# A change to a kernel

A Trainium2 kernel in raw Bass. Each change is traced through the code before it is run; then its result is given, and at the end why.

## The inputs

From the reference program:

~~~python
kernel_name = 'mk_dlrm_tower_d1_rec_r8_8b07ad'
~~~

The reference program's inputs, by name, type and shape:

~~~text
dense_ctx: float32 [2048, 16]
ids: int32 [2048, 39]
tbl_0: float32 [12500, 16]
tbl_1: float32 [1250, 16]
tbl_2: float32 [125000, 16]
tbl_3: float32 [1000, 16]
tbl_4: float32 [125000, 16]
tbl_5: float32 [12500, 16]
tbl_6: float32 [12500, 16]
tbl_7: float32 [1250, 16]
tbl_8: float32 [1250, 16]
tbl_9: float32 [1000, 16]
tbl_10: float32 [1000, 16]
tbl_11: float32 [1000, 16]
tbl_12: float32 [1000, 16]
tbl_13: float32 [1250, 16]
tbl_14: float32 [1250, 16]
tbl_15: float32 [1000, 16]
tbl_16: float32 [125000, 16]
tbl_17: float32 [12500, 16]
tbl_18: float32 [1250, 16]
tbl_19: float32 [1250, 16]
tbl_20: float32 [12500, 16]
tbl_21: float32 [125000, 16]
tbl_22: float32 [125000, 16]
tbl_23: float32 [1000, 16]
tbl_24: float32 [1250, 16]
tbl_25: float32 [1000, 16]
tbl_26: float32 [1000, 16]
tbl_27: float32 [1000, 16]
tbl_28: float32 [1000, 16]
tbl_29: float32 [12500, 16]
tbl_30: float32 [12500, 16]
tbl_31: float32 [1000, 16]
tbl_32: float32 [1000, 16]
tbl_33: float32 [12500, 16]
tbl_34: float32 [125000, 16]
tbl_35: float32 [125000, 16]
tbl_36: float32 [1250, 16]
tbl_37: float32 [1000, 16]
tbl_38: float32 [125000, 16]
W_top1: float32 [272, 512]
b_top1: float32 [512]
W_top2: float32 [512, 256]
b_top2: float32 [256]
W_top3: float32 [256, 1]
L0_rec_w0: float32 [39, 39, 128]
L0_rec_w1: float32 [39, 64, 128]
L0_rec_w2: float32 [39, 64, 128]
L0_rec_b0: float32 [128]
L0_rec_b1: float32 [128]
L0_rec_b2: float32 [128]
~~~

## The kernel

This version passes the check below.

~~~python
import concourse.bass as bass
from concourse import mybir
from contextlib import ExitStack
F32 = mybir.dt.float32
I32 = mybir.dt.int32
F32R = mybir.dt.float32r
ALU = mybir.AluOpType
ACT = mybir.ActivationFunctionType
AXIS = mybir.AxisListType
B, F, D, P = 2048, 39, 16, 128
S = 128
HALF = S // 2
GROUPS = B // P
CHUNKS = 4
CB = P // CHUNKS
N = CB * D
DIAG = 3
T0 = 7
R0 = DIAG * F
R0_LAST = 2 * F
TX = 20
WRAP = 20
RING = 6
SL0, SLX = (T0 + 1) // 2, TX // 2
SLC = SL0 + 2 * SLX
COLS = B * D
HALF_SLOT = 2
SPLIT_SLOTS = (1, 4, 7)
SPLIT_RING = 2
assert all(b - a >= RING for a, b in zip(SPLIT_SLOTS, SPLIT_SLOTS[SPLIT_RING:]))
SLOT_TILES = [(2 * k, 2 * k + 1) for k in range(SLX - 1)]
SLOT_TILES.insert(HALF_SLOT, (TX - 2, TX - 1))
SPLIT_TILES = [t for k in SPLIT_SLOTS for t in SLOT_TILES[k]]
PLAIN_TILES = [t for t in range(TX - 1) if t not in SPLIT_TILES]
SPLITS = len(SPLIT_TILES) + 1
ROUNDED_SLOTS = sorted((HALF_SLOT,) + SPLIT_SLOTS)
ROUNDED = len(ROUNDED_SLOTS)
EARLY = sum(k < RING for k in ROUNDED_SLOTS)
SUB_LAG = 2
X0_DIAG_DMAS, X0_PAIRS_DMAS, ST_DMAS = 2 * DIAG, 3, 4
RAW_DMAS, WEIGHT_DMAS, TOP_DMAS = 4, 8, 6
H1, H2, DENSE = 512, 256, 16
NB = 512
def top_order():
    steps = []
    for n in range(B // NB + 1):
        if n < B // NB:
            steps += [("h1", n, m) for m in range(H1 // P)]
        if n > 0:
            steps += [("h2", n - 1, m) for m in range(H2 // P)] + [("y", n - 1, 0)]
    return steps
TOP_ORDER = top_order()
TOP_STEPS = len(TOP_ORDER)
def last_h1(n):
    return TOP_ORDER.index(("h1", n, H1 // P - 1)) + 1
def build(nc, tables, ids, dense_t, w0f, w0s, w1, w2, b0, b1, b2, wt1, bt1, wt2, bt2, wt3, out):
    xt = nc.dram_tensor("x0_transposed", [F + WRAP, COLS], F32, kind="Internal").ap()
    ctx = ExitStack()
    with ctx:
        def sb(name, shape, dt=F32):
            return ctx.enter_context(nc.sbuf_tensor(name, shape, dt))
        def ps(name):
            return ctx.enter_context(nc.psum_tensor(name, [P, N], F32))
        def sem(name):
            return ctx.enter_context(nc.semaphore(name))
        x0_pairs = [sb(f"x0_pairs{i}", [P, TX, N]) for i in range(2)]
        x0_diag = sb("x0_diag", [P, T0 + 1, N])
        prod = sb("prod", [P, RING, 2, N])
        prod_hi = sb("prod_hi", [P, SPLIT_RING, 2, N], F32R)
        prod_lo = sb("prod_lo", [P, SPLIT_RING, 2, N], F32R)
        half_parts = sb("half_parts", [P, N], F32R)
        xk1 = sb("xk1", [P, N])
        xk2 = sb("xk2", [P, N])
        direct01 = sb("direct01", [P, N])
        direct2 = sb("direct2", [P, N])
        logit01 = sb("logit01", [P, B])
        logit2 = sb("logit2", [P, CB + B])
        idx = sb("idx", [P, F], I32)
        emb = sb("emb", [P, F * D])
        stage = sb("stage", [P, CHUNKS, D // 2, CB])
        ident = sb("ident", [P, P])
        w0_sb = sb("w0_sb", [P, T0, S])
        w_plain = [sb(f"w{n}_plain", [P, len(PLAIN_TILES), S]) for n in (1, 2)]
        w_hi = [sb(f"w{n}_hi", [P, SPLITS, S], F32R) for n in (1, 2)]
        w_lo = [sb(f"w{n}_lo", [P, SPLITS, S], F32R) for n in (1, 2)]
        wt3_sb = sb("wt3_sb", [P, H2 // P])
        b0_sb = sb("b0_sb", [P, 1])
        b1_sb = sb("b1_sb", [P, 1])
        b2_sb = sb("b2_sb", [P, 1])
        bt1_sb = sb("bt1_sb", [P, H1 // P])
        bt2_sb = sb("bt2_sb", [P, H2 // P])
        w0_swapped = x0_pairs[1][0:R0, 0:2, :].rearrange("p a n -> p (a n)")[:, 0:T0 * S]
        w_raw = [x0_pairs[1][:, 2 + 2 * i:4 + 2 * i, :].rearrange("p a n -> p (a n)")[:, 0:SPLITS * S]
                 for i in range(2)]
        def top_part(first, n):
            return x0_pairs[0][:, first:first + n, :].rearrange("p a n -> p (a n)")
        wt1a_sb, wt1b_sb, wt1c_sb = top_part(0, 1), top_part(1, 1), top_part(2, 1)[0:DENSE]
        wt2_sb = top_part(3, 2).rearrange("p (t n) -> p t n", n=H2)
        dense_sb = top_part(5, 4)[0:DENSE]
        h2_sb = top_part(9, 4).rearrange("p (i m n) -> p i m n", i=2, n=NB)
        y_sb = top_part(13, 4)[0:1]
        h1_sb = x0_diag[:].rearrange("p (i m) n -> p i m n", i=2)
        z = [ps("z0"), ps("z1"), ps("z2")]
        turned = [ps("turned0"), ps("turned1")]
        top = z + [ps("top0"), ps("top1"), ps("top2")]
        swapped_in = sem("swapped_in")
        raw_in = sem("raw_in")
        w0_summed = sem("w0_summed")
        w_hi_ready = sem("w_hi_ready")
        w_split = sem("w_split")
        weights_in = sem("weights_in")
        top_weights_in = sem("top_weights_in")
        ident_zero = sem("ident_zero")
        ident_ready = sem("ident_ready")
        idx_in = sem("idx_in")
        gather_started = sem("gather_started")
        gathered = sem("gathered")
        turned_ready = sem("turned_ready")
        stage_ready = sem("stage_ready")
        xt_stored = sem("xt_stored")
        x0_diag_in = sem("x0_diag_in")
        x0_pairs_in = [sem(f"x0_pairs_in{i}") for i in range(2)]
        prod_ready = sem("prod_ready")
        hi_ready = sem("hi_ready")
        lo_ready = sem("lo_ready")
        slot_free = sem("slot_free")
        xk_ready = [sem("xk1_ready"), sem("xk2_ready")]
        direct01_ready = sem("direct01_ready")
        direct2_ready = sem("direct2_ready")
        summed01 = sem("summed01")
        summed2 = sem("summed2")
        h_ready = sem("h_ready")
        h_relu = sem("h_relu")
        y_stored = sem("y_stored")
        block = ctx.enter_context(nc.Block())
        @block.sync
        def _(sp):
            sp.dma_start(w0_swapped, w0s).then_inc(swapped_in, 16)
            sp.dma_start(w0_sb[0:R0].rearrange("p t s -> p (t s)"), w0f).then_inc(swapped_in, 16)
            plain = len(PLAIN_TILES)
            for n, w in enumerate((w1, w2)):
                raw = w_raw[n].rearrange("p (t s) -> p t s", s=S)
                sp.dma_start(raw[:, 0:SPLITS - 1], w[:, plain:plain + SPLITS - 1]).then_inc(raw_in, 16)
                sp.dma_start(raw[:, SPLITS - 1], w[:, TX - 1]).then_inc(raw_in, 16)
            loads = [(w_plain[0][:], w1[:, 0:plain]), (w_plain[1][:], w2[:, 0:plain]),
                     (b0_sb[:], b0), (b1_sb[:], b1), (b2_sb[:], b2),
                     (bt1_sb[:], bt1), (bt2_sb[:], bt2), (wt3_sb[:], wt3)]
            assert len(loads) == WEIGHT_DMAS
            for dst, src in loads:
                sp.dma_start(dst, src).then_inc(weights_in, 16)
            slots_done = sp.alloc_register("slots_done")
            def ahead(value):
                return value if isinstance(value, int) else sp.snap(value)
            def store_group(bt):
                first = ahead(bt * (P * D))
                sp.wait_ge(stage_ready, 2 * (bt + 1))
                cols = xt[:, bass.ds(first, P * D)].rearrange(
                    "f (c e n) -> f c e n", c=CHUNKS, e=2)
                for half in range(2):
                    src = stage[half:2 * F:2].rearrange("p c d b -> p c (d b)")
                    sp.dma_start(cols[0:F, :, half, :], src).then_inc(xt_stored, 16)
                    sp.dma_start(cols[F:F + WRAP, :, half, :], src[0:WRAP]).then_inc(xt_stored, 16)
            def load_chunk(bt, c):
                first = ahead(bt * (P * D) + c * N)
                slots = (bt * CHUNKS + c) * SLC - SLC + SL0 + 1
                if not isinstance(bt, int):
                    sp.reg_mov(slots_done, slots)
                    slots = slots_done
                if c == 0:
                    sp.wait_ge(xt_stored, 16 * ST_DMAS * (bt + 1))
                if not (isinstance(bt, int) and bt == c == 0):
                    sp.wait_ge(prod_ready, slots)
                chunk = xt[:, bass.ds(first, N)]
                for i in range(DIAG):
                    rows = slice(i * F, (i + 1) * F)
                    shifted = bass.AP(tensor=chunk.tensor, offset=chunk[i:i + F].offset,
                                      ap=[[COLS, F], [DIAG * COLS, T0], [1, N]])
                    sp.dma_start(x0_diag[rows, 0:T0, :], shifted).then_inc(x0_diag_in, 16)
                    sp.dma_start(x0_diag[rows, T0, :], chunk[0:F]).then_inc(x0_diag_in, 16)
                buf, loaded = x0_pairs[c % 2], x0_pairs_in[c % 2]
                for half in range(2):
                    src = chunk[half:half + F - 1].rearrange("(t two) n -> t two n", two=2)[:, 0, :]
                    sp.dma_start(buf[half * HALF:(half + 1) * HALF, 0:TX - 1, :],
                                 src.partition_broadcast(HALF)).then_inc(loaded, 16)
                src = chunk[F - 1:F].rearrange("o n -> (o n)")
                sp.dma_start(buf[:, TX - 1, :], src.partition_broadcast(P)).then_inc(loaded, 16)
            def load_top():
                sp.wait_ge(prod_ready, (GROUPS * CHUNKS - 1) * SLC + SL0 + 1)
                loads = [
                    (wt1a_sb[0:HALF], wt1[HALF:P]), (wt1a_sb[HALF:P], wt1[0:HALF]),
                    (wt1b_sb, wt1[P:2 * P]), (wt1c_sb, wt1[2 * P:2 * P + DENSE]),
                    (wt2_sb, wt2.rearrange("(t p) n -> p t n", p=P)), (dense_sb, dense_t),
                ]
                assert len(loads) == TOP_DMAS
                for dst, src in loads:
                    sp.dma_start(dst, src).then_inc(top_weights_in, 16)
            store_group(0)
            sp.wait_ge(w0_summed, 1)
            sp.wait_ge(w_split, 2)
            load_chunk(0, 0)
            def group(bt, last):
                for c in range(CHUNKS):
                    if c == 2 and not last:
                        store_group(bt + 1)
                    if c < CHUNKS - 1:
                        load_chunk(bt, c + 1)
                    elif not last:
                        load_chunk(bt + 1, 0)
                    else:
                        load_top()
            with sp.Fori(0, GROUPS - 1) as bt:
                group(bt, False)
            group(GROUPS - 1, True)
            sp.wait_ge(h_relu, TOP_STEPS)
            sp.dma_start(out, y_sb).then_inc(y_stored, 16)
            sp.wait_ge(y_stored, 16)
        @block.gpsimd
        def _(pool):
            nc.gpsimd.memset(ident[:], 0.0).then_inc(ident_zero, 1)
            pool.wait_ge(ident_zero, 1)
            nc.gpsimd.affine_select(out=ident[:], in_=ident[:], compare_op=ALU.not_equal, fill=1.0,
                                    base=0, pattern=[[-1, P]], channel_multiplier=1
                                    ).then_inc(ident_ready, 1)
            def gather(bt, first):
                if not first:
                    pool.wait_ge(gathered, 16 * F * bt)
                    pool.sem_inc(gather_started, 1)
                pool.dma_start(idx[:], ids[bass.ds(bt * P, P), :]).then_inc(idx_in, 16)
                pool.wait_ge(idx_in, 16 * (bt + 1))
                if not first:
                    pool.wait_ge(turned_ready, 2 * bt)
                pool.sem_inc(gather_started, 1)
                for f in range(F):
                    nc.gpsimd.indirect_dma_start(
                        out=emb[:, f * D:(f + 1) * D], out_offset=None, in_=tables[f],
                        in_offset=bass.IndirectOffsetOnAxis(ap=idx[:, f:f + 1], axis=0),
                    ).then_inc(gathered, 16)
            gather(0, True)
            with pool.Fori(1, GROUPS) as bt:
                gather(bt, False)
        @block.vector
        def _(dve):
            nc.vector.memset(z[2][:], 0.0).then_inc(summed2, 1)
            dve.sem_inc(slot_free, RING)
            dve.wait_ge(swapped_in, 32)
            w0 = w0_sb[0:R0].rearrange("p t s -> p (t s)")
            nc.vector.tensor_tensor(w0, w0, w0_swapped, ALU.add).then_inc(w0_summed, 1)
            for n in range(2):
                dve.wait_ge(w_hi_ready, n + 1)
                nc.vector.tensor_tensor(w_lo[n][:].rearrange("p t s -> p (t s)"), w_raw[n],
                                        w_hi[n][:].bitcast(F32).rearrange("p t s -> p (t s)"),
                                        ALU.subtract).then_inc(w_split, 1)
            def product(slot, pos, a, xk):
                rows, n = a.shape[0], a.shape[1]
                dve.wait_ge(slot_free, slot + 1)
                nc.vector.tensor_tensor(prod[0:rows, pos % RING, 0:n, :], a,
                                        xk.unsqueeze(1).broadcast_to([rows, n, N]),
                                        ALU.mult).then_inc(prod_ready, 1)
            def layer0(slot, pos, chunk):
                dve.wait_ge(x0_diag_in, 16 * X0_DIAG_DMAS * (chunk + 1))
                for k in range(SL0):
                    n = min(2, T0 - 2 * k)
                    product(slot + k, pos + k, x0_diag[0:R0, 2 * k:2 * k + n, :],
                            x0_diag[0:R0, T0, :])
            def low_parts(k, pos, split, layer, chunk):
                dve.wait_ge(hi_ready, (chunk * 2 + layer - 1) * ROUNDED + ROUNDED_SLOTS.index(k) + 1)
                held = prod[:, pos % RING]
                if k == HALF_SLOT:
                    nc.vector.tensor_tensor(half_parts[HALF:P], held[HALF:P, 1, :],
                                            half_parts[HALF:P].bitcast(F32),
                                            ALU.subtract).then_inc(lo_ready, 1)
                else:
                    nc.vector.tensor_tensor(prod_lo[:, split % SPLIT_RING], held,
                                            prod_hi[:, split % SPLIT_RING].bitcast(F32),
                                            ALU.subtract).then_inc(lo_ready, 1)
            def layer(n, slot, pos, split, copies, xk, chunk, sums_at, sums):
                for k in range(SLX + SUB_LAG):
                    if k < SLX:
                        t = SLOT_TILES[k][0]
                        product(slot + k, pos + k, copies[:, t:t + 2, :], xk[:])
                    if k - SUB_LAG in ROUNDED_SLOTS:
                        low_parts(k - SUB_LAG, pos + k - SUB_LAG, split, n, chunk)
                        split += k - SUB_LAG in SPLIT_SLOTS
                    if k == sums_at:
                        sums()
                return split
            def sum01(chunk):
                dve.wait_ge(direct01_ready, 2 * chunk + 2)
                nc.vector.tensor_reduce(logit01[:, bass.ds(chunk * CB, CB)],
                                        direct01[:].rearrange("p (d b) -> p b d", b=CB),
                                        AXIS.X, ALU.add).then_inc(summed01, 1)
            def sum2(chunk):
                dve.wait_ge(direct2_ready, chunk + 1)
                nc.vector.tensor_reduce(logit2[:, bass.ds(chunk * CB, CB)],
                                        direct2[:].rearrange("p (d b) -> p b d", b=CB),
                                        AXIS.X, ALU.add).then_inc(summed2, 1)
            layer0(0, 0, 0)
            def group(bt, last):
                split = 0
                for c in range(CHUNKS):
                    chunk = bt * CHUNKS + c
                    slot, pos = SL0 + chunk * SLC, SL0 + c * SLC
                    copies = x0_pairs[c % 2]
                    dve.wait_ge(x0_pairs_in[c % 2],
                                16 * X0_PAIRS_DMAS * (bt * (CHUNKS // 2) + c // 2 + 1))
                    dve.wait_ge(xk_ready[0], chunk + 1)
                    split = layer(1, slot, pos, split, copies, xk1, chunk, 8, lambda: sum2(chunk))
                    slot, pos = slot + SLX, pos + SLX
                    if not (last and c == CHUNKS - 1):
                        layer0(slot, pos, chunk + 1)
                        slot, pos = slot + SL0, pos + SL0
                    dve.wait_ge(xk_ready[1], chunk + 1)
                    split = layer(2, slot, pos, split, copies, xk2, chunk, 3, lambda: sum01(chunk))
            with dve.Fori(0, GROUPS - 1) as bt:
                group(bt, False)
            group(GROUPS - 1, True)
            sum2(GROUPS * CHUNKS)
        @block.scalar
        def _(act):
            def fill_stage(bt):
                if not (isinstance(bt, int) and bt == 0):
                    act.wait_ge(xt_stored, 16 * ST_DMAS * bt)
                for q in range(2):
                    act.wait_ge(turned_ready, 2 * bt + q + 1)
                    nc.scalar.copy(stage[0:2 * F, :, 4 * q:4 * q + 4, :].rearrange("p c d b -> p d c b"),
                                   turned[q][0:2 * F].rearrange("p (d c b) -> p d c b", d=4, c=CHUNKS)
                                   ).then_inc(stage_ready, 1)
            def round_slots(slots, slot, pos, split):
                for k in slots:
                    act.wait_ge(prod_ready, slot + k + 1)
                    held = prod[:, (pos + k) % RING]
                    if k == HALF_SLOT:
                        nc.scalar.copy(half_parts[:], held[:, 1, :]).then_inc(hi_ready, 1)
                    else:
                        nc.scalar.copy(prod_hi[:, split % SPLIT_RING], held).then_inc(hi_ready, 1)
                        split += 1
                return split
            def hand_on(layer, xk, b, slots):
                act.wait_ge(slot_free, RING + slots)
                nc.scalar.activation(xk[0:HALF], z[layer][0:HALF], ACT.Relu, bias=b[0:HALF])
                nc.scalar.activation(xk[HALF:P], z[layer][0:HALF], ACT.Relu, bias=b[0:HALF]
                                     ).then_inc(xk_ready[layer], 1)
            def direct_0():
                nc.scalar.activation(direct01[HALF:P], z[0][HALF:P], ACT.Relu, bias=b0_sb[HALF:P]
                                     ).then_inc(direct01_ready, 1)
            def direct_2(chunk, slots):
                act.wait_ge(slot_free, RING + slots)
                act.wait_ge(summed2, chunk + 1)
                nc.scalar.activation(direct2[:], z[2][:], ACT.Relu, bias=b2_sb[:]
                                     ).then_inc(direct2_ready, 1)
            act.wait_ge(raw_in, 16 * RAW_DMAS)
            for n in range(2):
                nc.scalar.copy(w_hi[n][:].rearrange("p t s -> p (t s)"), w_raw[n]
                               ).then_inc(w_hi_ready, 1)
            act.wait_ge(weights_in, 16 * WEIGHT_DMAS)
            fill_stage(0)
            hand_on(0, xk1, b0_sb, SL0)
            direct_0()
            def group(bt, last):
                split = 0
                for c in range(CHUNKS):
                    chunk = bt * CHUNKS + c
                    slot, pos = SL0 + chunk * SLC, SL0 + c * SLC
                    split = round_slots(ROUNDED_SLOTS[:EARLY], slot, pos, split)
                    direct_2(chunk, slot)
                    split = round_slots(ROUNDED_SLOTS[EARLY:], slot, pos, split)
                    slot, pos = slot + SLX, pos + SLX
                    hand_on(1, xk2, b1_sb, slot)
                    nc.scalar.activation(direct01[0:HALF], z[1][HALF:P], ACT.Relu, bias=b1_sb[HALF:P]
                                         ).then_inc(direct01_ready, 1)
                    if c == 1 and not last:
                        fill_stage(bt + 1)
                    if last and c == CHUNKS - 1:
                        split = round_slots(ROUNDED_SLOTS, slot, pos, split)
                    else:
                        slot, pos = slot + SL0, pos + SL0
                        split = round_slots(ROUNDED_SLOTS[:EARLY], slot, pos, split)
                        hand_on(0, xk1, b0_sb, slot)
                        act.wait_ge(summed01, chunk + 1)
                        direct_0()
                        split = round_slots(ROUNDED_SLOTS[EARLY:], slot, pos, split)
            with act.Fori(0, GROUPS - 1) as bt:
                group(bt, False)
            group(GROUPS - 1, True)
            direct_2(GROUPS * CHUNKS, SLC * CHUNKS * GROUPS)
            for step, (kind, n, m) in enumerate(TOP_ORDER):
                act.wait_ge(h_ready, step + 1)
                acc = top[step % len(top)]
                if kind == "h1":
                    nc.scalar.activation(h1_sb[:, n % 2, m, :], acc[:], ACT.Relu,
                                         bias=bt1_sb[:, m:m + 1]).then_inc(h_relu, 1)
                elif kind == "h2":
                    nc.scalar.activation(h2_sb[:, n % 2, m, :], acc[:], ACT.Relu,
                                         bias=bt2_sb[:, m:m + 1]).then_inc(h_relu, 1)
                else:
                    nc.scalar.copy(y_sb[:, n * NB:(n + 1) * NB], acc[0:1, :]).then_inc(h_relu, 1)
        @block.tensor
        def _(pe):
            def transpose_group(bt):
                pe.wait_ge(gathered, 16 * F * (bt + 1))
                if not (isinstance(bt, int) and bt == 0):
                    pe.wait_ge(stage_ready, 2 * bt)
                for d in range(D // 2):
                    ins = nc.tensor.transpose(turned[d // 4][0:2 * F, d % 4 * P:(d % 4 + 1) * P],
                                              emb[:, d:F * D:D // 2], ident[:])
                    if d % 4 == 3:
                        ins.then_inc(turned_ready, 1)
            def layer0(slot, pos):
                for k in range(SL0):
                    pe.wait_ge(prod_ready, slot + k + 1)
                    for t in range(2 * k, min(2 * k + 2, T0)):
                        rows = R0_LAST if t == T0 - 1 else R0
                        ins = nc.tensor.matmul(z[0][:], w0_sb[0:rows, t, :],
                                               prod[0:rows, (pos + k) % RING, t % 2, :],
                                               start=(t == 0), stop=(t == T0 - 1))
                    ins.then_inc(slot_free, 1)
            def layer(n, slot, pos, split, chunk):
                whole, hi, lo = w_plain[n - 1], w_hi[n - 1], w_lo[n - 1]
                for k in range(SLX):
                    held = prod[:, (pos + k) % RING]
                    if k in ROUNDED_SLOTS:
                        pe.wait_ge(lo_ready, (chunk * 2 + n - 1) * ROUNDED + ROUNDED_SLOTS.index(k) + 1)
                    else:
                        pe.wait_ge(prod_ready, slot + k + 1)
                    terms = []
                    for place, t in enumerate(SLOT_TILES[k]):
                        if t == TX - 1:
                            i = SPLITS - 1
                            terms += [(lo[:, i, :], half_parts[:]), (hi[:, i, :], half_parts[:])]
                        elif t in SPLIT_TILES:
                            i = SPLIT_TILES.index(t)
                            p_hi = prod_hi[:, split % SPLIT_RING, place, :]
                            p_lo = prod_lo[:, split % SPLIT_RING, place, :]
                            terms += [(lo[:, i, :], p_hi), (hi[:, i, :], p_lo), (hi[:, i, :], p_hi)]
                        else:
                            terms.append((whole[:, PLAIN_TILES.index(t), :], held[:, place, :]))
                    for i, (w, x) in enumerate(terms):
                        ins = nc.tensor.matmul(z[n][:], w, x, start=(k == i == 0),
                                               stop=(k == SLX - 1 and i == len(terms) - 1))
                    ins.then_inc(slot_free, 1)
                    split += k in SPLIT_SLOTS
                return split
            pe.wait_ge(ident_ready, 1)
            transpose_group(0)
            pe.wait_ge(w0_summed, 1)
            pe.wait_ge(w_split, 2)
            pe.wait_ge(weights_in, 16 * WEIGHT_DMAS)
            layer0(0, 0)
            def group(bt, last):
                split = 0
                for c in range(CHUNKS):
                    chunk = bt * CHUNKS + c
                    slot, pos = SL0 + chunk * SLC, SL0 + c * SLC
                    pe.wait_ge(direct01_ready, 2 * chunk + 1)
                    split = layer(1, slot, pos, split, chunk)
                    slot, pos = slot + SLX, pos + SLX
                    if c == 1 and not last:
                        transpose_group(bt + 1)
                    if not (last and c == CHUNKS - 1):
                        layer0(slot, pos)
                        slot, pos = slot + SL0, pos + SL0
                    pe.wait_ge(direct2_ready, chunk + 1)
                    split = layer(2, slot, pos, split, chunk)
            with pe.Fori(0, GROUPS - 1) as bt:
                group(bt, False)
            group(GROUPS - 1, True)
            pe.wait_ge(top_weights_in, 16 * TOP_DMAS)
            pe.wait_ge(summed01, GROUPS * CHUNKS)
            pe.wait_ge(summed2, GROUPS * CHUNKS + 2)
            pe.wait_ge(direct2_ready, GROUPS * CHUNKS + 1)
            for step, (kind, n, m) in enumerate(TOP_ORDER):
                acc = top[step % len(top)]
                if step >= len(top):
                    pe.wait_ge(h_relu, step - len(top) + 1)
                cols, rows = slice(n * NB, (n + 1) * NB), slice(m * P, (m + 1) * P)
                if kind == "h1":
                    terms = [(wt1a_sb[:, rows], logit01[:, cols]),
                             (wt1b_sb[:, rows], logit2[:, CB + n * NB:CB + (n + 1) * NB]),
                             (wt1c_sb[:, rows], dense_sb[:, cols])]
                elif kind == "h2":
                    pe.wait_ge(h_relu, last_h1(n))
                    terms = [(wt2_sb[:, k, rows], h1_sb[:, n % 2, k, :]) for k in range(H1 // P)]
                else:
                    pe.wait_ge(h_relu, step)
                    terms = [(wt3_sb[:, k:k + 1], h2_sb[:, n % 2, k, :]) for k in range(H2 // P)]
                for k, (w, x) in enumerate(terms):
                    ins = nc.tensor.matmul(acc[0:w.shape[1]], w, x, start=(k == 0),
                                           stop=(k == len(terms) - 1))
                ins.then_inc(h_ready, 1)
def kernel(**inputs):
    import numpy as np
    import concourse.bacc as bacc
    from concourse.bass_utils import run_bass_kernel_spmd
    raw = {k: np.asarray(v) for k, v in inputs.items()}
    h = np.arange(F)
    w0 = raw["L0_rec_w0"]
    w0f = np.zeros((R0, T0, S), w0.dtype)
    w0s = np.zeros((R0, T0, S), w0.dtype)
    for j in range(F // 2 + 1):
        t, rows = j // DIAG, slice(j % DIAG * F, (j % DIAG + 1) * F)
        w0f[rows, t] = w0[h, (h + j) % F]
        if j > 0:
            w0s[rows, t] = w0[(h + j) % F, h]
    def by_tile(w):
        rows = w.reshape(F * HALF, S)
        tiles = [rows[t * P:(t + 1) * P] for t in PLAIN_TILES + SPLIT_TILES]
        tiles.append(np.concatenate([rows[(TX - 1) * P:]] * 2))
        return np.ascontiguousarray(np.stack(tiles, axis=1))
    arrays = {f"in_tbl_{f}": raw[f"tbl_{f}"] for f in range(F)}
    arrays.update(
        in_ids=raw["ids"],
        in_dense_t=np.ascontiguousarray(raw["dense_ctx"].T),
        in_w0f=w0f.reshape(R0, T0 * S),
        in_w0s=w0s.reshape(R0, T0 * S),
        in_w1=by_tile(raw["L0_rec_w1"]),
        in_w2=by_tile(raw["L0_rec_w2"]),
        in_b0=raw["L0_rec_b0"].reshape(S, 1),
        in_b1=raw["L0_rec_b1"].reshape(S, 1),
        in_b2=raw["L0_rec_b2"].reshape(S, 1),
        in_wt1=raw["W_top1"],
        in_bt1=np.ascontiguousarray(raw["b_top1"].reshape(H1 // P, P).T),
        in_wt2=raw["W_top2"],
        in_bt2=np.ascontiguousarray(raw["b_top2"].reshape(H2 // P, P).T),
        in_wt3=np.ascontiguousarray(raw["W_top3"].reshape(H2 // P, P).T),
    )
    nc = bacc.Bacc("TRN2", target_bir_lowering=False, num_devices=1)
    aps = {k: nc.dram_tensor(k, a.shape, mybir.dt.from_np(a.dtype), kind="ExternalInput").ap()
           for k, a in arrays.items()}
    out = nc.dram_tensor("out_y", (1, B), F32, kind="ExternalOutput").ap()
    names = ["ids", "dense_t", "w0f", "w0s", "w1", "w2", "b0", "b1", "b2",
             "wt1", "bt1", "wt2", "bt2", "wt3"]
    build(nc, [aps[f"in_tbl_{f}"] for f in range(F)], *(aps["in_" + k] for k in names), out)
    r = run_bass_kernel_spmd(nc, [arrays], core_ids=[0])
    return r.results[0]["out_y"].reshape(B, 1)
~~~

## The check

Each version is built for the chip and then run in the instruction-level simulator with its race detector on. The run must end, and the outputs must be finite and agree with the reference within bounds. A version can fail by a data race, a semaphore race, a deadlock, NaN or inf, wrong values, a read of memory that it has not written, or a refusal by the build. The simulator fills memory that was never written with NaN and refuses most reads of bytes that still belong to an earlier tile. The race detector takes semaphore waits and drains, with what follows from them, as order. Queue order serves between TensorE's matmuls and transposes, except in the row-tile case below; on another engine it does not order a compute instruction's write after an earlier compute instruction's read, whatever the distance. It also counts as data races, when nothing orders them, two engines on one PSUM bank and 32-partition quadrant, reads included; two matmuls from different row tiles of one tiling mode into one bank and quadrant; and two Pool instructions in which different Q7 cores both read or both write the same 16 partitions, the cores being counted from each operand's start partition. A wait on an engine's compute instruction covers its earlier compute instructions. Most reads of SBUF or PSUM bytes last written under another tensor's name are refused, padding included.

## Change 1, to the kernel above

~~~diff
--- before.py
+++ after.py
@@ -24,8 +24,8 @@
 SL0, SLX = (T0 + 1) // 2, TX // 2
 SLC = SL0 + 2 * SLX
 COLS = B * D
-HALF_SLOT = 2
-SPLIT_SLOTS = (1, 4, 7)
+HALF_SLOT = 6
+SPLIT_SLOTS = (2,5,8)
 SPLIT_RING = 2
 assert all(b - a >= RING for a, b in zip(SPLIT_SLOTS, SPLIT_SLOTS[SPLIT_RING:]))
 SLOT_TILES = [(2 * k, 2 * k + 1) for k in range(SLX - 1)]
@@ -71,9 +71,9 @@
         half_parts = sb("half_parts", [P, N], F32R)
         xk1 = sb("xk1", [P, N])
         xk2 = sb("xk2", [P, N])
-        direct01 = sb("direct01", [P, N])
+        direct01 = [sb(f"direct01_{i}", [P, N]) for i in range(2)]
         direct2 = sb("direct2", [P, N])
-        logit01 = sb("logit01", [P, B])
+        logit01 = sb("logit01", [P, CB + B])
         logit2 = sb("logit2", [P, CB + B])
         idx = sb("idx", [P, F], I32)
         emb = sb("emb", [P, F * D])
@@ -127,11 +127,13 @@
         xk_ready = [sem("xk1_ready"), sem("xk2_ready")]
         direct01_ready = sem("direct01_ready")
         direct2_ready = sem("direct2_ready")
+        direct01_cleared = sem("direct01_cleared")
         summed01 = sem("summed01")
         summed2 = sem("summed2")
         h_ready = sem("h_ready")
         h_relu = sem("h_relu")
         y_stored = sem("y_stored")
+        print("left", nc.sbuf_bytes_remaining)
         block = ctx.enter_context(nc.Block())
         @block.sync
         def _(sp):
@@ -240,6 +242,7 @@
                 gather(bt, False)
         @block.vector
         def _(dve):
+            nc.vector.memset(direct01[1][:], 0.0).then_inc(direct01_cleared, 1)
             nc.vector.memset(z[2][:], 0.0).then_inc(summed2, 1)
             dve.sem_inc(slot_free, RING)
             dve.wait_ge(swapped_in, 32)
@@ -273,7 +276,7 @@
                     nc.vector.tensor_tensor(prod_lo[:, split % SPLIT_RING], held,
                                             prod_hi[:, split % SPLIT_RING].bitcast(F32),
                                             ALU.subtract).then_inc(lo_ready, 1)
-            def layer(n, slot, pos, split, copies, xk, chunk, sums_at, sums):
+            def layer(n, slot, pos, split, copies, xk, chunk):
                 for k in range(SLX + SUB_LAG):
                     if k < SLX:
                         t = SLOT_TILES[k][0]
@@ -281,13 +284,11 @@
                     if k - SUB_LAG in ROUNDED_SLOTS:
                         low_parts(k - SUB_LAG, pos + k - SUB_LAG, split, n, chunk)
                         split += k - SUB_LAG in SPLIT_SLOTS
-                    if k == sums_at:
-                        sums()
                 return split
-            def sum01(chunk):
-                dve.wait_ge(direct01_ready, 2 * chunk + 2)
+            def sum01(chunk, c):
+                dve.wait_ge(direct01_ready, 2 * chunk + 1)
                 nc.vector.tensor_reduce(logit01[:, bass.ds(chunk * CB, CB)],
-                                        direct01[:].rearrange("p (d b) -> p b d", b=CB),
+                                        direct01[(c + 1) % 2][:].rearrange("p (d b) -> p b d", b=CB),
                                         AXIS.X, ALU.add).then_inc(summed01, 1)
             def sum2(chunk):
                 dve.wait_ge(direct2_ready, chunk + 1)
@@ -304,16 +305,19 @@
                     dve.wait_ge(x0_pairs_in[c % 2],
                                 16 * X0_PAIRS_DMAS * (bt * (CHUNKS // 2) + c // 2 + 1))
                     dve.wait_ge(xk_ready[0], chunk + 1)
-                    split = layer(1, slot, pos, split, copies, xk1, chunk, 8, lambda: sum2(chunk))
+                    split = layer(1, slot, pos, split, copies, xk1, chunk)
                     slot, pos = slot + SLX, pos + SLX
                     if not (last and c == CHUNKS - 1):
                         layer0(slot, pos, chunk + 1)
                         slot, pos = slot + SL0, pos + SL0
+                    sum2(chunk)
+                    sum01(chunk, c)
                     dve.wait_ge(xk_ready[1], chunk + 1)
-                    split = layer(2, slot, pos, split, copies, xk2, chunk, 3, lambda: sum01(chunk))
+                    split = layer(2, slot, pos, split, copies, xk2, chunk)
             with dve.Fori(0, GROUPS - 1) as bt:
                 group(bt, False)
             group(GROUPS - 1, True)
+            sum01(GROUPS * CHUNKS, 0)
             sum2(GROUPS * CHUNKS)
         @block.scalar
         def _(act):
@@ -340,8 +344,8 @@
                 nc.scalar.activation(xk[0:HALF], z[layer][0:HALF], ACT.Relu, bias=b[0:HALF])
                 nc.scalar.activation(xk[HALF:P], z[layer][0:HALF], ACT.Relu, bias=b[0:HALF]
                                      ).then_inc(xk_ready[layer], 1)
-            def direct_0():
-                nc.scalar.activation(direct01[HALF:P], z[0][HALF:P], ACT.Relu, bias=b0_sb[HALF:P]
+            def direct_0(c):
+                nc.scalar.activation(direct01[c % 2][HALF:P], z[0][HALF:P], ACT.Relu, bias=b0_sb[HALF:P]
                                      ).then_inc(direct01_ready, 1)
             def direct_2(chunk, slots):
                 act.wait_ge(slot_free, RING + slots)
@@ -355,7 +359,7 @@
             act.wait_ge(weights_in, 16 * WEIGHT_DMAS)
             fill_stage(0)
             hand_on(0, xk1, b0_sb, SL0)
-            direct_0()
+            direct_0(0)
             def group(bt, last):
                 split = 0
                 for c in range(CHUNKS):
@@ -366,7 +370,7 @@
                     split = round_slots(ROUNDED_SLOTS[EARLY:], slot, pos, split)
                     slot, pos = slot + SLX, pos + SLX
                     hand_on(1, xk2, b1_sb, slot)
-                    nc.scalar.activation(direct01[0:HALF], z[1][HALF:P], ACT.Relu, bias=b1_sb[HALF:P]
+                    nc.scalar.activation(direct01[c % 2][0:HALF], z[1][HALF:P], ACT.Relu, bias=b1_sb[HALF:P]
                                          ).then_inc(direct01_ready, 1)
                     if c == 1 and not last:
                         fill_stage(bt + 1)
@@ -377,7 +381,7 @@
                         split = round_slots(ROUNDED_SLOTS[:EARLY], slot, pos, split)
                         hand_on(0, xk1, b0_sb, slot)
                         act.wait_ge(summed01, chunk + 1)
-                        direct_0()
+                        direct_0(c + 1)
                         split = round_slots(ROUNDED_SLOTS[EARLY:], slot, pos, split)
             with act.Fori(0, GROUPS - 1) as bt:
                 group(bt, False)
@@ -465,7 +469,7 @@
                 group(bt, False)
             group(GROUPS - 1, True)
             pe.wait_ge(top_weights_in, 16 * TOP_DMAS)
-            pe.wait_ge(summed01, GROUPS * CHUNKS)
+            pe.wait_ge(summed01, GROUPS * CHUNKS + 1)
             pe.wait_ge(summed2, GROUPS * CHUNKS + 2)
             pe.wait_ge(direct2_ready, GROUPS * CHUNKS + 1)
             for step, (kind, n, m) in enumerate(TOP_ORDER):
@@ -474,7 +478,7 @@
                     pe.wait_ge(h_relu, step - len(top) + 1)
                 cols, rows = slice(n * NB, (n + 1) * NB), slice(m * P, (m + 1) * P)
                 if kind == "h1":
-                    terms = [(wt1a_sb[:, rows], logit01[:, cols]),
+                    terms = [(wt1a_sb[:, rows], logit01[:, CB + n * NB:CB + (n + 1) * NB]),
                              (wt1b_sb[:, rows], logit2[:, CB + n * NB:CB + (n + 1) * NB]),
                              (wt1c_sb[:, rows], dense_sb[:, cols])]
                 elif kind == "h2":
~~~

### Trace

1. Hunks in order.
 - `HALF_SLOT = 6`, `SPLIT_SLOTS = (2,5,8)`: touch SLOT_TILES, tile lists, ROUNDED_SLOTS, EARLY, the prod_hi/prod_lo ring and half_parts.
 - `direct01` becomes two [P, N] buffers; `logit01` grows to CB + B columns.
 - New semaphore `direct01_cleared`, and a print.
 - DVE memset of `direct01[1]`.
 - `layer` loses its sums callback. `sum01(chunk, c)` waits `2 * chunk + 1` and reads `direct01[(c + 1) % 2]`.
 - `sum2`, `sum01` move between layer0 and layer 2; a final `sum01(GROUPS * CHUNKS, 0)` is added.
 - ACT writes `direct01[c % 2]` and, in `direct_0(c + 1)`, the other buffer.
 - PE waits summed01 for 65, and h1 reads logit01 from column CB on.

2. Slot constants. SLX = 10, SL0 = 4, SLC = 24. SLOT_TILES is (0,1),(2,3),(4,5),(6,7),(8,9),(10,11),(18,19),(12,13),(14,15),(16,17). SPLIT_TILES = 4,5,10,11,14,15; 13 plain tiles; SPLITS = 7. ROUNDED_SLOTS = [2,5,6,8], ROUNDED = 4, EARLY = 2. The assert tests 8 - 2 >= 6 and holds. `by_tile` is built from the same lists, so weights match tiles. Tile 18 stays plain at place 0 and tile 19 is place 1 of slot 6, as `held[:, 1, :]` expects.

3. Can the split ring be overwritten early? Global product g waits slot_free >= g + 1; with the initial 6, this means slots through g - 6 were freed. Slot 8 reuses slot 2's entry, distance 6: freed. From layer 1 to layer 2 without layer0 between (last chunk) the slots run 2,5,8,12,15,18: distances 12 - 5 and 15 - 8 are 7. From layer 2 to the next layer 1 the distance is also 7. half_parts recurs at distance 10 or more. Closed by `dve.wait_ge(slot_free, slot + 1)`, on which prod_ready to ACT depends.

4. Does the lag of two block a product? Low parts of 2, 5, 6, 8 run at k = 4, 7, 8, 10. Product 8 needs slot 2 freed, whose low part came at k = 4. Product 9 needs slot 3. Layer0's first products need slots 4 and 5 freed; low 5 came at k = 7. No cycle. ACT rounds 2 and 5, does direct_2, then 6 and 8; low 6 waits for hi_ready index 3, after direct_2. direct_2(chunk) needs slots before `slot` freed and summed2 >= chunk + 1, which sum2(chunk - 1) gave in the previous chunk. Closed.

5. Space, per partition in bytes: x0_pairs 81920, x0_diag 16384, prod 24576, prod_hi and prod_lo 16384, half_parts 2048, xk 4096, direct01 4096, direct2 2048, logits 2 × 8320, idx 156, emb 2496, stage 4096, ident 512, w0 3584, w_plain 13312, w_hi and w_lo 14336, small ones 44. The sum is 206728. The Trainium skill's SBUF page gives about 208 KiB = 212992 usable. It fits with about 6 KB left.

6. First read of `direct01[1]`. In chunk 0 sum01(0, 0) reads buffer 1 on DVE. The writer is DVE's first memset. Nobody waits on `direct01_cleared`; is the read ordered? The next DVE instruction, z2's memset, raises summed2 to 1. ACT's direct_2(0) waits summed2 >= 1, then raises direct2_ready to 1, and sum2(0) waits for that just before sum01(0). A wait on z2's memset covers the earlier memset. Ordered and written.

7. Buffer reuse. ACT direct_0(chunk + 1) writes the buffer that sum01(chunk) reads. `act.wait_ge(summed01, chunk + 1)` precedes it. In chunk 0 this is summed01 >= 1, given before DVE's layer 2, so it does not block. The z1 activation of chunk 5 (c = 1) writes buffer 1, last read by sum01(4); ACT waited for summed01 >= 5 in chunk 4. CHUNKS is even, so parity carries over the group edge: direct_0(4) writes buffer 0, and next c is 0. Closed.

8. Data wait in sum01(chunk). direct01_ready is 1 after the initial direct_0(0). Each chunk adds one for the z1 half, reaching 2·chunk + 2, and then one for direct_0(c + 1), reaching 2·chunk + 3. sum01(5) waits 11: chunk 4's z1 half gave 10 and direct_0 for chunk 5 gave 11. Both halves of chunk 4 are then present. That is correct in the middle, and no cycle arises, since direct_0 for chunk 5 needs only sum01(4).

9. The last trip. GROUPS = 16, CHUNKS = 4, so there are 64 chunks. After both groups of loops DVE runs `sum01(GROUPS * CHUNKS, 0)`, so its wait is direct01_ready >= 2·64 + 1 = 129. How many increments exist? The initial direct_0(0) gives 1. The z1 activation in each chunk gives 64. direct_0(c + 1) sits in the `else` of `if last and c == CHUNKS - 1:`, so chunk 63 skips it, which gives 63. The total is 128. Cross-check: the earlier version's last sum01(63) waited `2 * 63 + 2` = 128, exactly the maximum. No other instruction increments this semaphore. The wait for 129 cannot be met.

10. What follows. DVE stops before the final reduce, so summed01 stays at 64 and sum2(64) never issues. PE stops at `pe.wait_ge(summed01, GROUPS * CHUNKS + 1)`, 65. ACT completes direct_2(64, 1536), since layer 2 of chunk 63 is freed and sum2(63) brought summed2 to 65. It then stops at `act.wait_ge(h_ready, 1)`, and sync stops at h_relu. Every engine that remains waits for ever.

11. Remaining places. The h1 columns from CB match the one-chunk shift: sum01(chunk) stores chunk - 1 at column chunk·CB, and chunk 64 would fill 2048..2079 of 2080. z1 is rewritten only after direct01_ready 2·chunk + 1, which covers the earlier z1 read. x0 loads wait on the first product of the next layer 1, and the moved sums read no x0 buffer. No earlier fault appears here.

12. Weighing. Ring reuse, the cleared buffer and parity all close, and no race is found before the tail. The missing 129th increment is certain on every schedule. The forecast is a hang in DVE's final sum01.

Verdict before the run: it deadlocks (chance of passing: 2 in 100).

### Result

The version deadlocked.

~~~text
DeadlockException: Deadlock detected!
simulate(): machine quiescent with 19 timeline(s) still parked — deadlock:
  core 0 I-1516: parked on SemWait { wait: SyncWait { sync_type: semaphore, id: 124, ant_name: Some("direct01_ready"), wait_mode: sem_ge_imm, wait_value: Some(129), wait_reg: None }, receive_overhead_ns: 7 }
  core 0 I-1868: parked on SemWait { wait: SyncWait { sync_type: semaphore, id: 129, ant_name: Some("h_ready"), wait_mode: sem_ge_imm, wait_value: Some(1), wait_reg: None }, receive_overhead_ns: 8 }
[cut]
~~~

## Trying a fix

Step 9 found it: `direct01_ready` parked at 129 is the final `sum01(GROUPS * CHUNKS, 0)`, while 1 + 64 + 63 = 128 increments exist. `h_ready` parked at 1 follows as in step 10. The last call needs 128; the other calls can keep `2 * chunk + 1`.

~~~diff
--- before.py
+++ after.py
@@ -286,6 +286,6 @@
                         split += k - SUB_LAG in SPLIT_SLOTS
                 return split
-            def sum01(chunk, c):
-                dve.wait_ge(direct01_ready, 2 * chunk + 1)
+            def sum01(chunk, c, ahead=1):
+                dve.wait_ge(direct01_ready, 2 * chunk + ahead)
                 nc.vector.tensor_reduce(logit01[:, bass.ds(chunk * CB, CB)],
                                         direct01[(c + 1) % 2][:].rearrange("p (d b) -> p b d", b=CB),
@@ -318,5 +318,5 @@
                 group(bt, False)
             group(GROUPS - 1, True)
-            sum01(GROUPS * CHUNKS, 0)
+            sum01(GROUPS * CHUNKS, 0, 0)
             sum2(GROUPS * CHUNKS)
         @block.scalar
~~~

The final wait becomes 128, which the z1 activation of chunk 63 supplies; it and the earlier `direct_0` fill both halves of buffer 1. No ACT write to that buffer follows. The reduce then raises `summed01` to 65 and `sum2` raises `summed2` to 66, so PE enters the top steps. Waits inside the loop and the space total stay unchanged. The remaining risk is a fault in the tail or the values that the hang hid; the shifted columns match on both sides. Chance of passing: 93 in 100.

The patched version passed the check.

The run confirms that the final `sum01` now gets its count and that the outputs agree; the patched version was not run on a chip. The patch cures the fault and gives up nothing: the double buffer, the slot choices and the loop's waits stay. Inside the loop `ahead=1` still waits for one increment more than the data read needs, since both halves of the earlier chunk are written at `2 * chunk`. No run tested a smaller wait there.

## Why change 1 failed

A wait above the total of its increments never ends; that follows from the code. Before the change each call of `sum01` summed its own chunk inside the loop, where the z1 half of that chunk always supplied the count. The Trainium skill's hang page lists unsatisfiable semaphore waits as a hang cause, so a chip would hang too (not run).

The trace in hindsight. The forecast of a hang was right, and step 9 decided it. Step 8 has one false phrase: "direct_0 for chunk 5 needs only sum01(4)". ACT first runs `round_slots(ROUNDED_SLOTS[:EARLY], slot, pos, split)` and `hand_on(0, xk1, b0_sb, slot)`, so it also needs `prod_ready` and `slot_free`. DVE has issued those products before it reaches `sum01(5)`, so the absence of a cycle stands. The 206728 bytes, 1536 slots and `summed2` of 65 recount correctly. The patched version keeps the slot choices and the double buffer, which settles for the simulator the doubts of steps 3, 4, 5 and 7. It still has no wait on `direct01_cleared`, so its pass also bears out step 6, which found that order through `direct2_ready`.

To carry over. When a consumer is delayed by one chunk and gets an extra call after the loop, count the producer's increments including the branch that the last chunk skips, and compare that total with the wait value of the extra call.
